# A change to a kernel

A Trainium2 kernel in Tile for eight cores. Each change is traced through the code before it is run; then its result is given, and at the end why.

## The inputs

From the reference program:

~~~python
kernel_name = 'mk_vit_tower_d1_tok_img768_r4_5b4ac8'
~~~

The reference program's inputs, by name, type and shape, before any split over the cores:

~~~text
x: bfloat16 [64, 3, 224, 224]
L0_tok_W_lin: bfloat16 [192, 768]
L0_tok_b_lin: bfloat16 [192]
L0_tok_cls_token: bfloat16 [1, 192]
L0_attn_Wq: bfloat16 [192, 192]
L0_attn_bq: bfloat16 [192]
L0_attn_Wk: bfloat16 [192, 192]
L0_attn_bk: bfloat16 [192]
L0_attn_Wv: bfloat16 [192, 192]
L0_attn_bv: bfloat16 [192]
L0_ffn_posembed: bfloat16 [16, 192]
L0_ffn_pos_w: bfloat16 [192, 192]
L0_ffn_pos_b: bfloat16 [192]
L0_ffn_gate_w: bfloat16 [192, 192]
L0_ffn_gate_b: bfloat16 [192]
L0_ffn_eg_w: bfloat16 [16, 96, 192]
L0_ffn_eu_w: bfloat16 [16, 96, 192]
L0_ffn_ed_w: bfloat16 [16, 192, 192]
L0_ffn_sg_w: bfloat16 [192, 384]
L0_ffn_su_w: bfloat16 [192, 384]
L0_ffn_sd_w: bfloat16 [384, 192]
L0_ffn_ln_g: bfloat16 [192]
L0_ffn_ln_b: bfloat16 [192]
L0_ffn_m1_w: bfloat16 [192, 192]
L0_ffn_m1_b: bfloat16 [192]
L0_ffn_m2_w: bfloat16 [192, 192]
L0_ffn_m2_b: bfloat16 [192]
~~~

## The kernel

This version passes the check below.

~~~python
import math
import concourse.bass as bass
import concourse.tile as tile
from concourse import mybir
from concourse.masks import make_identity
F32 = mybir.dt.float32
BF = mybir.dt.bfloat16
I32 = mybir.dt.int32
I16 = mybir.dt.int16
ALU = mybir.AluOpType
ACT = mybir.ActivationFunctionType
D = 192
C = 96
NIMG = 8
TOK = 197
T = NIMG * TOK
NT = T // 128
REM = T - NT * 128
E = 16
NLB = E * REM // 128
L0 = REM
PB = 11
HMAX = 13.9
HSTEP = HMAX / (1 << (PB - 1))
KMID = float(1 << 19)
KHALF = 519000.0
MAGIC = 12582912.0
PSLACK = 1200.0
KBUFS = 5
LANES = 3
XBUFS = 1
ATH = 2000.0
TTH = 4000.0
PTH = 2500.0
def input_shard_spec():
    return {"x": (("core_a", "core_b", "hbm"), None, None, None)}
def _stages(n, keep):
    st = []
    p = 1
    while p < n:
        k = p
        while k >= 1:
            prs = []
            for x in range(n):
                if k == p:
                    ok = (x // k) % 2 == 0
                else:
                    q = x % (2 * p)
                    ok = (q // k) % 2 == 1 and q + k < 2 * p
                if ok and x + k < n:
                    prs.append(x)
            moves = []
            prs = [x for x in prs if x // (2 * p) * 2 * p + p < n]
            if 2 * p > n:
                if k == p // 2:
                    moves = [x for x in prs if x >= keep]
                    prs = [x for x in prs if x < keep]
                elif k == p:
                    prs = [x for x in prs if x < n - p]
                else:
                    prs = [x for x in prs if x + k < n - (p - keep)]
            if prs:
                st.append((k, prs, moves))
            k //= 2
        p *= 2
    live = set(range(keep))
    res = []
    for k, prs, moves in reversed(st):
        both, mx, mn = [], [], []
        after = set(live)
        moves = [x for x in moves if x in live]
        live -= set(moves)
        mvsrc = {x + k for x in moves}
        for x in prs:
            a, b = x in live, (x + k) in live
            if a and b:
                both.append(x)
            elif a:
                mx.append(x)
            elif b:
                mn.append(x)
        for x in both + mx + mn:
            live.add(x)
            live.add(x + k)
        live |= mvsrc
        wrote = set(both) | set(mx) | {x + k for x in both + mn} | set(moves)
        res.append((k, both, mx, mn, sorted(after - wrote), moves))
    return res[::-1]
def _groups(xs):
    xs = sorted(xs)
    runs = []
    for x in xs:
        if runs and runs[-1][0] + runs[-1][1] == x:
            runs[-1][1] += 1
        else:
            runs.append([x, 1])
    def fold(items):
        out = []
        i = 0
        while i < len(items):
            x0, key = items[i]
            n, step = 1, 0
            j = i + 1
            while j < len(items) and items[j][1] == key:
                d = items[j][0] - items[j - 1][0]
                if n == 1:
                    step = d
                elif d != step:
                    break
                n += 1
                j += 1
            out.append((x0, (n, step if n > 1 else 0, key)))
            i = j
        return out
    l1 = fold([(x, r) for x, r in runs])
    l2 = fold(l1)
    res = []
    for x0, (no, so, (nm, sm, r)) in l2:
        res.append((x0, no, so, nm, sm, r))
    return res
STAGES = _stages(D, C)
def _split(both, share):
    n = len(both)
    want = int(n * share + 0.5)
    if want == 0:
        return n
    best = None
    for g in range(max(1, want * 3 // 4), min(n, want * 5 // 4 + 1) + 1):
        cost = len(_groups(both[:n - g])) * 69 + len(_groups(both[n - g:])) * 140 + abs(g - want) * 16
        if best is None or cost < best[0]:
            best = (cost, n - g)
    return best[1]
def _wires(t, g, b, shift=0):
    x0, no, so, nm, sm, r = g
    ap = [list(t.ap[0])]
    if no > 1:
        ap.append([so * b, no])
    if nm > 1:
        ap.append([sm * b, nm])
    ap.append([1, r * b])
    return bass.AP(t.tensor, t.offset + (x0 + shift) * b, ap)
def _plan(share):
    res = []
    for k, both, mx, mn, cp, mv in STAGES:
        nd = _split(both, share) if share > 0 else len(both)
        res.append((k, _groups(both + mx), _groups(both[:nd] + mn), _groups(both[nd:]), _groups(cp), _groups(mv)))
    return res
SHARES = (0.0, 0.15, 0.3, 0.45)
PLANS = {s: _plan(s) for s in SHARES}
def _gsize(gs):
    return sum(g[1] * g[3] * g[5] for g in gs)
def _cost(pl, b):
    k, gmx, gmn, ggp, gcp, gmv = pl
    dve = sum(70 + 1.04 * b * _gsize([g]) for g in gmx + gmn)
    pool = sum(250 + 4.48 * b * _gsize([g]) for g in ggp)
    return dve, pool
class _Meter:
    def __init__(self, eng, key, load):
        self._eng, self._key, self._load = eng, key, load
        self._fs = None
    _done = {}
    @staticmethod
    def _sorts(x):
        return x.tensor.name.startswith(("K_", "KF", "KL"))
    def __getattr__(self, name):
        fn = getattr(self._eng, name)
        def call(*a, **k):
            o = k["out"] if "out" in k else a[0]
            n = 1
            for s in o.shape[1:]:
                n *= s
            if self._key == "T":
                lhs = a[1]
                c = 30 + n / 1.4 * (4 if lhs.dtype == F32 else 1)
            elif self._key == "P":
                c = 110 + n * (2.24 if name == "tensor_tensor" else 1.07)
            elif self._key == "A":
                c = 70 + 0.83 * n + (300 if "accum_out" in k else 0)
                fs = a[2] if len(a) > 2 else None
                if fs in (ACT.Exp, ACT.Silu) and fs != self._fs:
                    self._fs = fs
                    c += 1300
            else:
                c = 70 + 1.04 * n
            if name == "tensor_tensor" and k.get("op") == ALU.pow:
                c += 350
            ld = self._load
            start = ld[self._key]
            if not self._sorts(o):
                for x in list(a[1:]) + [v for q, v in k.items() if q != "out"]:
                    t = getattr(x, "tensor", None)
                    if t is not None and not self._sorts(x):
                        when, who = self._done.get(t.name, (0.0, None))
                        if who not in (None, self._key):
                            start = max(start, when + 100)
            ld[self._key] = start + c
            self._done[o.tensor.name] = (ld[self._key], self._key)
            return fn(*a, **k)
        return call
NST = len(STAGES)
def kernel(tc, ins, outs):
    nc = tc.nc
    out = outs[0]
    _Meter._done = {}
    busy = {"D": 0.0, "A": 0.0, "T": 0.0, "P": 0.0}
    V, A, P, PE_ = (_Meter(e, k, busy) for e, k in ((nc.vector, "D"), (nc.scalar, "A"), (nc.gpsimd, "P"), (nc.tensor, "T")))
    QA = nc.scalar
    from contextlib import ExitStack
    with ExitStack() as es:
        cp = es.enter_context(tc.sbuf_pool(name="const", bufs=1))
        wk = es.enter_context(tc.sbuf_pool(name="work", bufs=2))
        pp = es.enter_context(tc.psum_pool(name="ps", bufs=1))
        def ps(tag, shape, dt=F32, bufs=1):
            return pp.tile(shape, dt, name=tag, tag=tag, bufs=bufs)
        lp = es.enter_context(tc.sbuf_pool(name="left", bufs=1))
        pre_es = ExitStack()
        pre = pre_es.enter_context(tc.sbuf_pool(name="pre", bufs=1))
        ident = cp.tile([128, 128], BF, name="ident")
        make_identity(nc, ident[:])
        def warm(n):
            wps = ps("w", [128, 4, 128], F32, 2)
            for i in range(n):
                PE_.matmul(wps[:, i % 4, :], ident[:], ident[:], start=True, stop=True)
        warm(16)
        identf = cp.tile([128, 128], F32, name="identf")
        V.tensor_copy(out=identf[:], in_=ident[:])
        def load(name, shape, src, eng=None, dt=BF, pool=None):
            t = (pool or cp).tile(shape, dt, name=name)
            (eng or nc.sync).dma_start(out=t[:], in_=src)
            return t
        x = ins["x"]
        isq = 1.0 / math.sqrt(D)
        Xs = {}
        def loadx(n):
            X = wk.tile([C, 16 + 14 * 224], BF, name="X", bufs=XBUFS)
            Xs[n] = X
            P.memset(X[:, 0:16], 0.0)
            for c in range(3):
                src = x[n, c, :, :].rearrange("(pi si) w -> si pi w", si=16)
                nc.sync.dma_start(out=X[c * 16:c * 16 + 16, 16:].rearrange("p (a w) -> p a w", w=224), in_=src)
                nc.sync.dma_start(
                    out=X[48 + c * 16:64 + c * 16, 16:].rearrange("p (a w) -> p a w", w=224)[:, :, 0:216],
                    in_=src[:, :, 8:224],
                )
        kc = "(c p) f -> p c f"
        wl_nat = load("wl_nat", [C, 2, 768], ins["L0_tok_W_lin"].rearrange(kc, p=C), pool=pre)
        bc = cp.tile([33, D], BF, name="bc")
        V.memset(bc[:], 0.0)
        QA.dma_start(out=bc[0:1, :], in_=ins["L0_tok_b_lin"].rearrange("(o f) -> o f", o=1))
        QA.dma_start(out=bc[32:33, :], in_=ins["L0_tok_cls_token"][:, :])
        aux = cp.tile([33, 99], BF, name="aux")
        V.memset(aux[:], 0.0)
        V.memset(aux[0:1, 1:99], 1.0)
        V.memset(aux[32:33, 0:1], 1.0)
        wkvT = cp.tile([C + 1, 2, 2 * D], F32, name="wkvT")
        bkv = pre.tile([C + 1, 2 * D], BF, name="bkv")
        QA.dma_start(out=bkv[C:C + 1, 0:D], in_=ins["L0_attn_bk"].rearrange("(o f) -> o f", o=1))
        QA.dma_start(out=bkv[C:C + 1, D:2 * D], in_=ins["L0_attn_bv"].rearrange("(o f) -> o f", o=1))
        V.tensor_copy(out=wkvT[C:C + 1, 1, :], in_=bkv[C:C + 1, :])
        wkn = load("wkn", [C, 2, D], ins["L0_attn_Wk"].rearrange(kc, p=C), QA, pool=pre)
        wvn = load("wvn", [C, 2, D], ins["L0_attn_Wv"].rearrange(kc, p=C), QA, pool=pre)
        wq1b = pre.tile([C, 2, D + 1], BF, name="wq1b")
        QA.dma_start(out=wq1b[:, :, 0:D], in_=ins["L0_attn_Wq"].rearrange(kc, p=C))
        with nc.allow_non_contiguous_dma(reason="bias column"):
            QA.dma_start(out=wq1b[:, :, D:D + 1], in_=ins["L0_attn_bq"].rearrange("(c p o) -> p c o", p=C, o=1))
        loadx(0)
        wq1 = cp.tile([C, 2, D + 1], F32, name="wq1")
        P.tensor_copy(out=wq1[:], in_=wq1b[:])
        wT = cp.tile([C, 8, D], BF, name="wT")
        for c in range(2):
            p = ps("pa", [C, 8, C], BF, 3)
            v = wl_nat[:, c, :].rearrange("p (cs h s) -> p s h cs", h=2, s=8)
            wl_r = pre.tile([C, 8, 2, 48], BF, name="wl_r", bufs=2)
            for h in range(2):
                V.tensor_copy(out=wl_r[:, :, h, :], in_=v[:, :, h, :])
            for s in range(8):
                PE_.transpose(p[:, s, :], wl_r[:, s, :, :].rearrange("p h c -> p (h c)"), ident[0:C, 0:C])
            V.tensor_copy(out=wT[:, :, c * C:(c + 1) * C], in_=p[:])
        for wi, wn in enumerate((wkn, wvn)):
            p = ps("pa", [C, 2, D], BF, 3)
            for dc in range(2):
                for ec in range(2):
                    PE_.transpose(p[:, dc, ec * C:(ec + 1) * C], wn[:, ec, dc * C:(dc + 1) * C], ident[0:C, 0:C])
            V.tensor_copy(out=wkvT[0:C, :, wi * D:(wi + 1) * D], in_=p[:])
        warm(32)
        nhalf = cp.tile([128, 1], F32, name="nhalf")
        V.memset(nhalf[:], -0.5)
        first_aggr, last_aggr, last_patch = [None], [None], [None]
        def ln_multi(srcs, eps):
            res = []
            for src, m in srcs:
                st = wk.tile([128, 6], F32, name="st", bufs=4)
                mv = wk.tile([128, 2], F32, name="mv", bufs=4)
                rs = wk.tile([128, 1], F32, name="rs", bufs=4)
                nb = wk.tile([128, 1], F32, name="nb", bufs=4)
                V.bn_stats(st[0:m, :], src)
                last_aggr[0] = V.bn_aggr(mv[0:m, :], st[0:m, :])
                if first_aggr[0] is None:
                    first_aggr[0] = 0
                elif first_aggr[0] == 0:
                    first_aggr[0] = last_aggr[0]
                res.append((m, mv, rs, nb))
            yield
            for m, mv, rs, nb in res:
                P.tensor_scalar(out=rs[0:m, :], in0=mv[0:m, 1:2], scalar1=eps, scalar2=None, op0=ALU.add)
                P.tensor_tensor(out=rs[0:m, :], in0=rs[0:m, :], in1=nhalf[0:m, :], op=ALU.pow)
                P.tensor_scalar(out=nb[0:m, :], in0=mv[0:m, 0:1], scalar1=rs[0:m, :], scalar2=-1.0, op0=ALU.mult, op1=ALU.mult)
            yield
            return [(rs, nb) for m, mv, rs, nb in res]
        hnTs, codes, h2s, hbs, hls, K0s, KFs = {}, {}, {}, {}, {}, {}, {}
        code0 = []
        last_dma = [None]
        kf_live = []
        posts = []
        def PARTS(t):
            return [(0, NLB)] if t < 0 else [(0, E)]
        def rows_of(t):
            return REM if t < 0 else 128
        def pieces(g0, m):
            res = []
            a = g0
            while a < g0 + m:
                if a < L0:
                    t, c, e = -1, a, L0
                else:
                    t = (a - L0) // 128
                    c, e = (a - L0) % 128, L0 + (t + 1) * 128
                e = min(e, g0 + m)
                res.append((t, c, a - g0, e - a))
                a = e
            return res
        def slot(t):
            if t not in hnTs:
                nr = rows_of(t)
                sfx = "L" if t < 0 else ""
                nb = 1 if t < 0 else 4
                hnTs[t] = wk.tile([C + 1, 2, nr], F32, name="hnT" + sfx, bufs=nb)
                P.memset(hnTs[t][C:C + 1, 1, :], 1.0)
                if t >= 0:
                    codes[t] = wk.tile([nr, D], I32, name="code", bufs=nb)
                h2s[t] = wk.tile([nr, D], F32, name="h2t" + sfx, bufs=1 if t < 0 else 7)
        def image(n):
            if n not in Xs:
                loadx(n)
                yield
            X = Xs[n]
            xnT = wk.tile([C + 1, 2, TOK], F32, name="xnT", bufs=1)
            P.memset(xnT[C:C + 1, 1, :], 1.0)
            hps = [ps("h", [99, D], F32, 2) for _ in range(2)]
            kvs = []
            for k in range(2):
                m = 99 - k
                t0 = 99 * k
                hp = hps[k]
                PE_.matmul(hp[0:m, :], aux[:, k:99], bc[:], start=True, stop=False)
                for s in range(8):
                    o = s + 16 * t0
                    last_patch[0] = PE_.matmul(hp[0:m, :], X[:, o:o + 16 * (m - 1) + 1:16], wT[:, s, :], start=False, stop=(s == 7))
                yield
            if n == 0:
                img0.append(last_patch[0])
            yield
            if n + 1 < NIMG and XBUFS > 1:
                loadx(n + 1)
            MT = ((99, 0), (98, 99))
            lns = yield from ln_multi([(hps[k][0:m, :], m) for k, (m, t0) in enumerate(MT)], 1e-5)
            xns = []
            for k, (m, t0) in enumerate(MT):
                xn = wk.tile([99, D], F32, name="xn", tag="xhn", bufs=2)
                rs, nb = lns[k]
                A.activation(xn[0:m, :], hps[k][0:m, :], ACT.Identity, bias=nb[0:m, :], scale=rs[0:m, :])
                xns.append(xn)
            yield
            tps = []
            for k, (m, t0) in enumerate(MT):
                tp = ps("pa", [C, 2, 100], F32, 3)
                for c in range(2):
                    PE_.transpose(tp[:, c, 0:m], xns[k][0:m, c * C:(c + 1) * C], identf[0:m, 0:m])
                tps.append(tp)
            yield
            for k, (m, t0) in enumerate(MT):
                A.copy(xnT[0:C, :, t0:t0 + m], tps[k][:, :, 0:m])
            yield
            kps = []
            for k, (m, t0) in enumerate(MT):
                kp = ps("pa", [99, 2 * D], F32, 3)
                PE_.matmul(kp[0:m, :], xnT[0:C, 0, t0:t0 + m], wkvT[0:C, 0, :], start=True, stop=False)
                PE_.matmul(kp[0:m, :], xnT[0:C + 1, 1, t0:t0 + m], wkvT[:, 1, :], start=False, stop=True)
                kps.append(kp)
                yield
            for k, (m, t0) in enumerate(MT):
                kv = wk.tile([99, 2 * D], F32, name="kv", bufs=2)
                A.copy(kv[0:m, :], kps[k][0:m, :])
                kvs.append(kv)
            yield
            KV = ps("pa", [C, 2, D], F32, 3)
            for ec in range(2):
                for k in range(2):
                    m = 99 - k
                    PE_.matmul(KV[:, ec, :], kvs[k][0:m, ec * C:(ec + 1) * C], kvs[k][0:m, D:2 * D], start=(k == 0), stop=(k == 1))
            yield
            KVs = wk.tile([C, 2, D], F32, name="KVs", bufs=1)
            A.activation(KVs[:], KV[:], ACT.Copy, scale=isq)
            yield
            Mp = ps("pa", [C + 1, 2, D], F32, 3)
            for dc in range(2):
                for ec in range(2):
                    PE_.matmul(Mp[0:C + dc, dc, :], wq1[:, ec, dc * C:dc * C + C + dc], KVs[:, ec, :], start=(ec == 0), stop=(ec == 1))
            yield
            M = wk.tile([C + 1, 2, D], F32, name="M", bufs=1)
            A.copy(M[0:C, 0, :], Mp[0:C, 0, :])
            A.copy(M[:, 1, :], Mp[:, 1, :])
            yield
            for k in range(2):
                m = 99 - k
                t0 = 99 * k
                hp = hps[k]
                PE_.matmul(hp[0:m, :], xnT[0:C, 0, t0:t0 + m], M[0:C, 0, :], start=False, stop=False, skip_group_check=True)
                PE_.matmul(hp[0:m, :], xnT[:, 1, t0:t0 + m], M[:, 1, :], start=False, stop=True, skip_group_check=True)
                yield
            lns = yield from ln_multi([(hps[k][0:m, :], m) for k, (m, t0) in enumerate(MT)], 1e-5)
            hns, h2l, cds, tps = [], [], [], []
            for k, (m, t0) in enumerate(MT):
                for t, c, o, l in pieces(n * TOK + t0, m):
                    slot(t)
                rs, nb = lns[k]
                hn = wk.tile([99, D], F32, name="hn", tag="xhn", bufs=2)
                A.activation(hn[0:m, :], hps[k][0:m, :], ACT.Identity, bias=nb[0:m, :], scale=rs[0:m, :])
                h2 = wk.tile([99, D], F32, name="h2", bufs=2)
                A.copy(h2[0:m, :], hps[k][0:m, :])
                hns.append(hn)
                h2l.append(h2)
            yield
            for k, (m, t0) in enumerate(MT):
                cd = wk.tile([99, D], I32, name="cd", bufs=2)
                A.activation(cd[0:m, :], hns[k][0:m, :], ACT.Copy, scale=1.0 / HSTEP, bias=float(1 << (PB - 1)))
                tp = ps("pa", [C, 2, 100], F32, 3)
                for c in range(2):
                    PE_.transpose(tp[:, c, 0:m], hns[k][0:m, c * C:(c + 1) * C], identf[0:m, 0:m])
                cds.append(cd)
                if n == 0 and k == 0:
                    code0.append(cd)
                tps.append(tp)
            yield
            for k, (m, t0) in enumerate(MT):
                for t, c, o, l in pieces(n * TOK + t0, m):
                    A.copy(hnTs[t][0:C, :, c:c + l], tps[k][:, :, o:o + l])
                    if t >= 0:
                        nc.sync.dma_start(out=codes[t][c:c + l, :], in_=cds[k][o:o + l, :])
                    last_dma[0] = nc.sync.dma_start(out=h2s[t][c:c + l, :], in_=h2l[k][o:o + l, :])
            yield
        def drain(g):
            for _ in g:
                pass
        done_img = [1]
        img0 = []
        drain(image(0))
        patch0 = img0[0]
        with tc.issue_after(patch0.ins):
            posb = pre.tile([1, D], BF, name="posb")
            QA.dma_start(out=posb[:], in_=ins["L0_ffn_pos_b"].rearrange("(o f) -> o f", o=1))
            pemb = load("pemb", [E, D], ins["L0_ffn_posembed"][:, :], QA, pool=pre)
            posw = load("posw", [C, 2, D], ins["L0_ffn_pos_w"].rearrange(kc, p=C), QA, pool=pre)
            gatew = pre.tile([C + 1, 2, D], BF, name="gatew")
            QA.dma_start(out=gatew[0:C, :, :], in_=ins["L0_ffn_gate_w"].rearrange(kc, p=C))
            QA.dma_start(out=gatew[C:C + 1, 1, :], in_=ins["L0_ffn_gate_b"].rearrange("(o f) -> o f", o=1))
            ones1 = cp.tile([1, 128], BF, name="ones1")
            V.memset(ones1[:], 1.0)
            p = ps("w", [C, 2, E], BF, 2)
            for c in range(2):
                PE_.transpose(p[:, c, :], pemb[:, c * C:(c + 1) * C], ident[0:E, 0:E])
            pembT = pre.tile([C, 2, E], BF, name="pembT")
            V.tensor_copy(out=pembT[:], in_=p[:])
            pl = ps("w", [E, D], F32, 2)
            for c in range(2):
                PE_.matmul(pl[:], pembT[:, c, :], posw[:, c, :], start=(c == 0), stop=False)
            PE_.matmul(pl[:], ones1[0:1, 0:E], posb[:], start=False, stop=True)
            pmx = pre.tile([E, 1], F32, name="pmx")
            V.reduce_max(pmx[:], pl[:], axis=mybir.AxisListType.X)
            V.tensor_scalar(out=pmx[:], in0=pmx[:], scalar1=-1.0, scalar2=None, op0=ALU.mult)
            pe = pre.tile([E, D], F32, name="pe")
            psm = pre.tile([E, 1], F32, name="psm")
            A.activation(pe[:], pl[:], ACT.Exp, bias=pmx[:], accum_out=psm[:])
            V.reciprocal(psm[:], psm[:])
            V.tensor_scalar(out=pe[:], in0=pe[:], scalar1=psm[:], scalar2=None, op0=ALU.mult)
            pt = ps("w", [C, 2, E], F32, 2)
            for c in range(2):
                PE_.transpose(pt[:, c, :], pe[:, c * C:(c + 1) * C], identf[0:E, 0:E])
            peT = cp.tile([C + 1, 2, E], F32, name="peT")
            V.memset(peT[C:C + 1, :, :], 1.0)
            V.tensor_copy(out=peT[0:C, :, :], in_=pt[:])
            gbr = pre.tile([1, D], BF, name="gbr")
            QA.dma_start(out=gbr[:], in_=ins["L0_ffn_gate_b"].rearrange("(o f) -> o f", o=1))
            gm = pre.tile([C, 1], F32, name="gm")
            V.tensor_reduce(gm[:], gatew[0:C, :, :].rearrange("p c f -> p (c f)"), axis=mybir.AxisListType.X, op=ALU.max, apply_absolute_value=True)
            gmT = ps("w", [1, C], F32, 2)
            PE_.transpose(gmT[:], gm[:], identf[0:C, 0:C])
            g1 = pre.tile([1, 2], F32, name="g1")
            V.tensor_reduce(g1[:, 0:1], gmT[:], axis=mybir.AxisListType.X, op=ALU.max)
            V.tensor_reduce(g1[:, 1:2], gbr[:], axis=mybir.AxisListType.X, op=ALU.max, apply_absolute_value=True)
            V.scalar_tensor_tensor(out=g1[:, 0:1], in0=g1[:, 0:1], scalar=HMAX, in1=g1[:, 1:2], op0=ALU.mult, op1=ALU.add)
            V.tensor_scalar(out=g1[:, 0:1], in0=g1[:, 0:1], scalar1=1.0 / KHALF, scalar2=1e-20, op0=ALU.mult, op1=ALU.max)
            onesf = pre.tile([1, 128], F32, name="onesf")
            V.memset(onesf[:], 1.0)
            gpb = ps("w", [128, 1], F32, 2)
            PE_.matmul(gpb[:], onesf[:], g1[:, 0:1], start=True, stop=True)
            isc = cp.tile([128, 1], F32, name="isc")
            V.tensor_scalar(out=isc[:], in0=gpb[:], scalar1=1.0 / (1 << PB), scalar2=None, op0=ALU.mult)
            ks = pre.tile([128, 1], F32, name="ks")
            V.reciprocal(ks[:], gpb[:])
            V.tensor_scalar(out=peT[:], in0=peT[:], scalar1=ks[0:C + 1, :], scalar2=None, op0=ALU.mult)
            magic = cp.tile([1, 2 * D], BF, name="magic")
            V.memset(magic[:], MAGIC + KMID)
            rep = pre.tile([REM, E, REM], BF, name="rep")
            V.tensor_copy(out=rep[:], in_=ident[0:REM, 0:REM].unsqueeze(1).broadcast_to([REM, E, REM]))
        gwh = cp.tile([C + 1, 2, E, D], BF, name="gwh")
        gwl = cp.tile([C + 1, 2, E, D], BF, name="gwl")
        def gate_weights():
            for e in range(0, E, 4):
                for c in range(2):
                    q = C + c
                    f = pre.tile([C + 1, 4, D], F32, name="gwf", bufs=8)
                    V.tensor_tensor(
                        out=f[0:q],
                        in0=gatew[0:q, c, :].unsqueeze(1).broadcast_to([q, 4, D]),
                        in1=peT[0:q, c, e:e + 4].unsqueeze(2).broadcast_to([q, 4, D]),
                        op=ALU.mult,
                    )
                    A.copy(gwh[0:q, c, e:e + 4, :], f[0:q])
                    eng = P if c else V
                    eng.tensor_tensor(out=gwl[0:q, c, e:e + 4, :], in0=f[0:q], in1=gwh[0:q, c, e:e + 4, :], op=ALU.subtract)
        def kgen_left():
            hnT = hnTs[-1]
            hb = wk.tile([C + 1, 2, 128], BF, name="hb", bufs=6)
            P.tensor_copy(out=hb[0:C, :, 0:REM], in_=hnT[0:C, :, :])
            hbs[-1] = hb
            K = lp.tile([128, D, NLB], I32, name="KL", bufs=3)
            K0s[(-1, 0)] = K
            lT = pre.tile([C + 1, 2, E, REM], F32, name="lT")
            for c in range(2):
                q = C + c
                V.tensor_tensor(
                    out=lT[0:q, c, :, :],
                    in0=hnT[0:q, c, :].unsqueeze(1).broadcast_to([q, E, REM]),
                    in1=peT[0:q, c, :].unsqueeze(2).broadcast_to([q, E, REM]),
                    op=ALU.mult,
                )
            lh = pre.tile([C + 1, 2, E, REM], BF, name="lh")
            ll = pre.tile([C + 1, 2, E, REM], BF, name="ll")
            for c in range(2):
                q = C + c
                A.copy(lh[0:q, c], lT[0:q, c])
                V.tensor_tensor(out=ll[0:q, c], in0=lT[0:q, c], in1=lh[0:q, c], op=ALU.subtract)
            cf = pre.tile([REM, 2, D], BF, name="cf")
            V.tensor_copy(out=cf[:, 0, :], in_=code0[0][0:REM, :])
            V.tensor_tensor(out=cf[:, 1, :], in0=code0[0][0:REM, :], in1=cf[:, 0, :], op=ALU.subtract)
            lrow = pre.tile([128, NLB, D], I32, name="lrow")
            for j in range(NLB):
                cc = slice(j * 128, j * 128 + 128)
                cps = ps("w", [128, D], F32, 2)
                for c in range(2):
                    PE_.matmul(cps[:], rep[:].rearrange("p e r -> p (e r)")[:, cc], cf[:, c, :], start=(c == 0), stop=(c == 1))
                A.copy(lrow[:, j, :], cps[:])
                kp = ps("pa", [128, 2, D], F32, 3)
                for c in range(2):
                    q = C + c
                    for w in (lh, ll):
                        PE_.matmul(kp[:, 0, :], w[0:q, c].rearrange("p e r -> p (e r)")[:, cc], gatew[0:q, c, :], start=(c == 0 and w is lh), stop=False)
                PE_.matmul(kp[:, 0, :], ones1[:], magic[:, 0:D], start=False, stop=True)
                V.scalar_tensor_tensor(
                    out=K[:, :, j], in0=kp[:, 0, :].bitcast(I32), scalar=PB, in1=lrow[:, j, :],
                    op0=ALU.logical_shift_left, op1=ALU.bitwise_or)
        kgen_left()
        with tc.issue_after(first_aggr[0].ins):
            gate_weights()
        with tc.issue_after(last_dma[0].ins):
            egw = load("egw", [C, E, D], ins["L0_ffn_eg_w"].rearrange("e p f -> p e f"))
            euw = load("euw", [C, E, D], ins["L0_ffn_eu_w"].rearrange("e p f -> p e f"))
            edw = cp.tile([C, 2, E, D], BF, name="edw")
            for c in range(2):
                nc.sync.dma_start(out=edw[:, c, :, :], in_=ins["L0_ffn_ed_w"][:, c * C:(c + 1) * C, :].rearrange("e p f -> p e f"))
            sgw = load("sgw", [C, 2, 2 * D], ins["L0_ffn_sg_w"].rearrange(kc, p=C))
            suw = load("suw", [C, 2, 2 * D], ins["L0_ffn_su_w"].rearrange(kc, p=C))
            sdw = load("sdw", [C, 4, D], ins["L0_ffn_sd_w"].rearrange(kc, p=C))
            m1w = load("m1w", [C, 2, D], ins["L0_ffn_m1_w"].rearrange(kc, p=C), pool=pre)
            m2w = cp.tile([C + 1, 2, D], BF, name="m2w")
            nc.sync.dma_start(out=m2w[0:C, :, :], in_=ins["L0_ffn_m2_w"].rearrange(kc, p=C))
            nc.sync.dma_start(out=m2w[C:C + 1, 1, :], in_=ins["L0_ffn_m2_b"].rearrange("(o f) -> o f", o=1))
            lng = cp.tile([C, 2], BF, name="lng")
            lnb = cp.tile([C, 2], BF, name="lnb")
            m1b = cp.tile([C, 2], BF, name="m1b")
            with nc.allow_non_contiguous_dma(reason="per-feature vectors"):
                nc.sync.dma_start(out=lng[:], in_=ins["L0_ffn_ln_g"].rearrange("(c p) -> p c", p=C))
                nc.sync.dma_start(out=lnb[:], in_=ins["L0_ffn_ln_b"].rearrange("(c p) -> p c", p=C))
                nc.sync.dma_start(out=m1b[:], in_=ins["L0_ffn_m1_b"].rearrange("(c p) -> p c", p=C))
        m1g = cp.tile([C, 2, D], BF, name="m1g")
        for c in range(2):
            V.tensor_scalar(out=m1g[:, c, :], in0=m1w[:, c, :], scalar1=lng[:, c:c + 1], scalar2=None, op0=ALU.mult)
        m1bias = cp.tile([C, 2], F32, name="m1bias")
        pb = ps("w", [C, 2], F32, 2)
        for mc in range(2):
            for c in range(2):
                PE_.matmul(pb[:, mc:mc + 1], m1w[:, c, mc * C:(mc + 1) * C], lnb[:, c:c + 1], start=(c == 0), stop=(c == 1))
        V.tensor_tensor(out=m1bias[:], in0=pb[:], in1=m1b[:], op=ALU.add)
        pre_es.close()
        sp = es.enter_context(tc.sbuf_pool(name="sort", bufs=1))
        def kgen(t, pi):
            e0, B = PARTS(t)[pi]
            hnT = hnTs[t]
            if pi == 0:
                hb = wk.tile([C + 1, 2, 128], BF, name="hb", bufs=6)
                hl = wk.tile([C + 1, 2, 128], BF, name="hl", bufs=2)
                P.memset(hb[C:C + 1, 1, :], 1.0)
                P.memset(hl[C:C + 1, 1, :], 0.0)
                A.copy(hb[0:C, :, :], hnT[0:C, :, :])
                yield
                P.tensor_tensor(out=hl[0:C, :, :], in0=hnT[0:C, :, :], in1=hb[0:C, :, :], op=ALU.subtract)
                hbs[t] = hb
                hls[t] = hl
                yield
            hb, hl = hbs[t], hls[t]
            K = sp.tile([128, D, B], I32, name="K0", bufs=1)
            K0s[(t, pi)] = K
            kps = {}
            for i in range(0, B + 4, 2):
                if i < B:
                    kp = ps("pa", [128, 2, D], F32, 3)
                    e = e0 + i
                    for c in range(2):
                        q = C + c
                        for a, w in ((hb, gwh), (hb, gwl), (hl, gwh)):
                            PE_.matmul(kp[:], a[0:q, c, :], w[0:q, c, e:e + 2, :], start=(c == 0 and a is hb and w is gwh), stop=False)
                    PE_.matmul(kp[:], ones1[:], magic[:], start=False, stop=True)
                    kps[i] = kp
                j = i - 2
                cb = codes[t][:].unsqueeze(2).broadcast_to([128, D, 2])
                if 0 <= j < B:
                    pk = kps.pop(j)
                    pv = pk[:].rearrange("p b w -> p w b")
                    if t <= 0:
                        V.scalar_tensor_tensor(
                            out=K[:, :, j:j + 2], in0=pk[:].bitcast(I32).rearrange("p b w -> p w b"), scalar=PB, in1=cb,
                            op0=ALU.logical_shift_left, op1=ALU.bitwise_or)
                    else:
                        A.activation(K[:, :, j:j + 2], pv, ACT.Copy, scale=float(1 << PB), bias=-MAGIC * (1 << PB))
                j = i - 4
                if 0 <= j < B and t > 0:
                    P.tensor_tensor(out=K[:, :, j:j + 2], in0=K[:, :, j:j + 2], in1=cb, op=ALU.add)
                yield
        def step(g, n):
            for _ in range(n):
                if g is None:
                    return None
                try:
                    next(g)
                except StopIteration:
                    return None
            return g
        def sort(t, pi, share):
            left = t < 0
            B = PARTS(t)[pi][1]
            src = K0s.pop((t, pi))
            for si in range(NST):
                best = SHARES[0]
                if share():
                    alone = len(active) < 2
                    for s in SHARES[1:]:
                        cd, cpl = _cost(PLANS[s][si], B)
                        if busy["P"] + cpl <= busy["D"] + (0.8 * cd - 300 if alone else cd + PSLACK):
                            best = s
                k, gmx, gmn, ggp, gcp, gmv = PLANS[best][si]
                if si == NST - 1:
                    while kf_live:
                        if step(posts[0], 1) is None:
                            posts.pop(0)
                    kf_live.append(t)
                    dst = sp.tile([128, C, B], I32, name="KF", bufs=1)
                elif left:
                    dst = lp.tile([128, D, B], I32, name="KL", bufs=3)
                else:
                    dst = sp.tile([128, D, B], I32, name="K", bufs=KBUFS)
                sf = src[:].bitcast(F32)
                df = dst[:].bitcast(F32)
                si_, di_ = src[:], dst[:]
                for g in ggp:
                    P.tensor_tensor(out=_wires(di_, g, B, k), in0=_wires(si_, g, B), in1=_wires(si_, g, B, k), op=ALU.add)
                for g in gmx:
                    V.tensor_tensor(out=_wires(df, g, B), in0=_wires(sf, g, B), in1=_wires(sf, g, B, k), op=ALU.max)
                last = t == NT - 1 and len(active) < 2
                for gl, sh in ((gcp, 0), (gmv, k)):
                    for g in gl:
                        if last:
                            V.tensor_copy(out=_wires(df, g, B), in_=_wires(sf, g, B, sh))
                        else:
                            A.copy(_wires(df, g, B), _wires(sf, g, B, sh))
                for g in gmn:
                    V.tensor_tensor(out=_wires(df, g, B, k), in0=_wires(sf, g, B), in1=_wires(sf, g, B, k), op=ALU.min)
                for g in ggp:
                    o = _wires(di_, g, B, k)
                    P.tensor_tensor(out=o, in0=o, in1=_wires(di_, g, B), op=ALU.subtract)
                src = dst
                if si == NST - 1:
                    KFs[(t, pi)] = dst
                yield
        def post(t):
            left = t < 0
            nrow = rows_of(t)
            cols = slice(0, L0) if left else slice(L0 + t * 128, L0 + t * 128 + 128)
            hb = hbs.pop(t)
            fast = t == NT - 1
            W, WB = ("pa", 3) if fast else ("w", 2)
            if fast:
                y = ps("h", [128, D], F32, 2)
                fl = [sp.tile([128, D, E], I32, name="K", bufs=KBUFS)[:].rearrange("p a b -> p (a b)").bitcast(BF) for _ in range(2)]
                sa, su = (fl[0][0:C, o:o + 512].rearrange("p (a b) -> p a b", b=128) for o in (5120, 5632))
            else:
                y = ps("y", [128, D], F32, 1)
                sa = wk.tile([C, 4, 128], BF, name="sa", bufs=1)
                su = wk.tile([C, 4, 128], BF, name="su", tag="su", bufs=1)
            spl = []
            for wi, ww in enumerate((sgw, suw)):
                sps = ps(W, [C, 4, 128], F32, WB)
                for mc in range(4):
                    for c in range(2):
                        PE_.matmul(sps[:, mc, 0:nrow], ww[:, c, mc * C:(mc + 1) * C], hb[0:C, c, 0:nrow], start=(c == 0), stop=(c == 1))
                spl.append(sps)
                yield
            for wi, sps in enumerate(spl):
                A.activation((sa, su)[wi][:, :, 0:nrow], sps[:, :, 0:nrow], (ACT.Silu, ACT.Copy)[wi])
                yield
            P.tensor_tensor(out=sa[:, :, 0:nrow], in0=sa[:, :, 0:nrow], in1=su[:, :, 0:nrow], op=ALU.mult)
            yield
            for mc in range(4):
                PE_.matmul(y[0:nrow, :], sa[:, mc, 0:nrow], sdw[:, mc, :], start=(mc == 0), stop=False)
            for pi, (ee, B) in enumerate(PARTS(t)):
                NE = E if left else B
                while (t, pi) not in KFs:
                    yield
                KF = KFs.pop((t, pi))
                nk = wk.tile([128, E], F32, name="nk")
                P.tensor_scalar(out=nk[:, 0:B], in0=KF[:, 0, :], scalar1=isc[:], scalar2=-1.0, op0=ALU.mult, op1=ALU.mult)
                yield
                if fast:
                    ex, hq = (fl[0][:, o:o + C * E].rearrange("p (a b) -> p a b", b=E) for o in (0, C * E))
                    uT = fl[0][0:C, 2 * C * E:2 * C * E + E * 128]
                else:
                    ex = wk.tile([128, C, E], BF, name="ex", bufs=1)
                    hq = wk.tile([128, C, E], BF, name="hq", tag="hq", bufs=1)
                    uT = wk.tile([C, E * 128], BF, name="uT", bufs=1)
                sm = wk.tile([128, E], F32, name="sm")
                rb = wk.tile([128, E], BF, name="rb")
                groups = [slice(0, 8), slice(8, 16)] if fast else [slice(0, B)]
                for gs in groups:
                    nb_ = gs.stop - gs.start
                    for b in range(gs.start, gs.stop):
                        A.activation(ex[:, :, b], KF[:, :, b], ACT.Exp, bias=nk[:, b:b + 1], scale=isc[:], accum_out=sm[:, b:b + 1])
                        if b % 2 == 1 and not fast:
                            yield
                    V.tensor_scalar(out=KF[:, :, gs], in0=KF[:, :, gs], scalar1=(1 << PB) - 1, scalar2=None, op0=ALU.bitwise_and)
                    V.reciprocal(sm[:, gs], sm[:, gs])
                    V.tensor_copy(out=rb[:, gs], in_=sm[:, gs])
                    if not fast:
                        yield
                    A.activation(hq[:, :, gs], KF[:, :, gs], ACT.Copy, scale=HSTEP, bias=-HSTEP * (1 << (PB - 1)))
                    if gs is groups[-1]:
                        kf_live.pop()
                        if fast:
                            A.activation(fl[1][0:C, 1536:1537], nk[0:C, 0:1], ACT.Silu)
                    V.tensor_tensor(out=ex[:, :, gs], in0=ex[:, :, gs], in1=rb[:, gs].unsqueeze(1).broadcast_to([128, C, nb_]), op=ALU.mult)
                    if fast:
                        V.tensor_tensor(out=ex[:, :, gs], in0=ex[:, :, gs], in1=hq[:, :, gs], op=ALU.mult)
                    else:
                        yield
                        for i in range(4):
                            w4 = slice(24 * i, 24 * i + 24)
                            P.tensor_tensor(out=ex[:, w4, gs], in0=ex[:, w4, gs], in1=hq[:, w4, gs], op=ALU.mult)
                            yield
                tpl = []
                for b0 in range(0, B, 8):
                    w = min(8, B - b0)
                    tp = ps(W, [C, 8, 128], BF, WB)
                    for j in range(w):
                        PE_.transpose(tp[:, j, :], ex[:, :, b0 + j], ident[:])
                    tpl.append((b0, w, tp))
                    yield
                for i, (b0, w, tp) in enumerate(tpl):
                    if fast and i == 0:
                        V.tensor_copy(out=uT[:, b0 * 128:(b0 + w) * 128], in_=tp[:, 0:w, :].rearrange("p a b -> p (a b)"))
                    else:
                        A.copy(uT[:, b0 * 128:(b0 + w) * 128], tp[:, 0:w, :].rearrange("p a b -> p (a b)"))
                    yield
                gps, avs, sgs = {}, {}, {}
                idle = False
                for e in range(NE + 3):
                    if e < NE:
                        gp = ps(W, [C, 4, 128], F32, WB)
                        for wi, ww in enumerate((egw, euw)):
                            for mc in range(2):
                                PE_.matmul(gp[:, 2 * wi + mc, 0:nrow], ww[:, ee + e, mc * C:(mc + 1) * C], uT[:, e * nrow:(e + 1) * nrow], start=True, stop=True)
                        gps[e] = gp
                    if 1 <= e <= NE:
                        gp = gps.pop(e - 1)
                        idle = not active
                        if fast:
                            sg, av_ = (fl[1][0:C, o:o + 256].rearrange("p (a b) -> p a b", b=128) for o in (256 * (e % 3), 768 + 256 * (e % 3)))
                        else:
                            sg = wk.tile([C, 2, 128], BF, name="sg", bufs=3)
                        A.activation(sg[:, :, 0:nrow], gp[:, 0:2, 0:nrow], ACT.Silu)
                        if fast:
                            uu = gp[:, 2:4, :]
                        else:
                            uu = wk.tile([C, 2, 128], BF, name="uu", bufs=3)
                            if idle:
                                V.tensor_copy(out=uu[:, :, 0:nrow], in_=gp[:, 2:4, 0:nrow])
                            else:
                                A.copy(uu[:, :, 0:nrow], gp[:, 2:4, 0:nrow])
                        sgs[e - 1] = (sg, uu)
                    lag = 1 if fast else 2
                    if lag <= e <= NE + lag - 1:
                        sg, uu = sgs.pop(e - lag)
                        av = av_ if fast else wk.tile([C, 2, 128], BF, name="av", bufs=3)
                        (V if fast or idle else P).tensor_tensor(out=av[:, :, 0:nrow], in0=sg[:, :, 0:nrow], in1=uu[:, :, 0:nrow], op=ALU.mult)
                        avs[e - lag] = av
                    if e >= 3:
                        av = avs.pop(e - 3)
                        for mc in range(2):
                            PE_.matmul(y[0:nrow, :], av[:, mc, 0:nrow], edw[:, mc, ee + e - 3, :], start=False, stop=(ee + e - 3 == E - 1 and mc == 1))
                    yield
            yield
            ((rs, nb),) = yield from ln_multi([(y[0:nrow, :], nrow)], 1e-6)
            z = wk.tile([128, D], BF, name="z", bufs=1)
            A.activation(z[0:nrow, :], y[0:nrow, :], ACT.Identity, bias=nb[0:nrow, :], scale=rs[0:nrow, :])
            yield
            tp = ps(W, [C, 2, 128], BF, WB)
            for c in range(2):
                PE_.transpose(tp[:, c, 0:nrow], z[0:nrow, c * C:(c + 1) * C], ident[0:nrow, 0:nrow])
            yield
            zT = wk.tile([C, 4, 128], BF, name="zT", tag="su", bufs=1)[:, 0:2, :]
            A.copy(zT[:, :, 0:nrow], tp[:, :, 0:nrow])
            yield
            mp = ps(W, [C, 2, 128], F32, WB)
            sT = wk.tile([C + 1, 2, 128], BF, name="sT", bufs=1)
            P.memset(sT[C:C + 1, 1, :], 1.0)
            for mc in range(2):
                for c in range(2):
                    PE_.matmul(mp[:, mc, 0:nrow], m1g[:, c, mc * C:(mc + 1) * C], zT[:, c, 0:nrow], start=(c == 0), stop=(c == 1))
            yield
            for mc in range(2):
                A.activation(sT[0:C, mc, 0:nrow], mp[:, mc, 0:nrow], ACT.Silu, bias=m1bias[:, mc:mc + 1])
            yield
            op = ps(W, [128, D], F32, WB)
            PE_.matmul(op[0:nrow, :], sT[0:C, 0, 0:nrow], m2w[0:C, 0, :], start=True, stop=False)
            PE_.matmul(op[0:nrow, :], sT[:, 1, 0:nrow], m2w[:, 1, :], start=False, stop=True)
            yield
            ob = wk.tile([128, D], BF, name="ob", bufs=1)
            V.tensor_tensor(out=ob[0:nrow, :], in0=op[0:nrow, :], in1=h2s[t][:], op=ALU.add)
            yield
            every = wk.tile([128, 8, D], BF, name="every", tag="hq", bufs=1)
            with tc.collective(replica_groups=[list(range(8))], shared_outs=[every[0:nrow]], sems=1) as cc:
                (recv,) = cc.sems
                cc.remote_dma_broadcast_einops(every[0:nrow], ob[0:nrow, :], remote_sem=recv, repeat="R p f -> S p R f")
                cc.wait_inc(recv, 16, acquire=[every[0:nrow]])
            of = out[:, :, :].rearrange("(r n) t f -> r (n t) f", r=8)
            nc.sync.dma_start(out=of[:, cols, :].rearrange("r p f -> p r f"), in_=every[0:nrow])
            yield
        units = [(t, pi) for t in range(NT) for pi in range(len(PARTS(t)))]
        ready = set()
        def prep_all():
            for i, (t, pi) in enumerate(units):
                need = -(-(L0 + (t + 1) * 128) // TOK)
                while done_img[0] < need:
                    n = done_img[0]
                    done_img[0] += 1
                    yield from image(n)
                while i > 0 and units[i - 1] in K0s:
                    yield
                yield from kgen(t, pi)
                ready.add((t, pi))
        active = {}
        share = lambda: True
        active[(-1, 0)] = sort(-1, 0, lambda: False)
        prg = prep_all()
        half = NST // LANES
        tail_post = []
        nxt = 0
        since = 0
        ET = mybir.EngineType
        ORDER = {ET.PE, ET.Activation, ET.DVE, ET.Pool}
        def room():
            return busy["A"] < busy["D"] + ATH and busy["T"] < busy["D"] + TTH and busy["P"] < busy["D"] + PTH
        while active or posts or nxt < len(units) or not tail_post:
            if nxt < len(units) and len(active) < LANES and (since >= half or nxt == 0 or not active):
                u = units[nxt]
                if (since >= NST // 2 + 2 and len(active) < 2) or not active:
                    while u not in ready:
                        prg = step(prg, 1)
                if u in ready:
                    if nxt == 0:
                        es.enter_context(tc.manual_schedule(engines=ORDER))
                    active[u] = sort(*u, share)
                    nxt += 1
                    since = 0
            since += 1
            if nxt == len(units) and not tail_post and list(active) in ([], [(NT - 1, 0)]):
                tail_post.append(1)
                posts.append(post(NT - 1))
            for u in list(active) + ([None] if len(active) < LANES else []):
                for q in "ATP":
                    busy[q] = max(busy[q], busy["D"])
                if u is not None:
                    step(active[u], 1)
                    if u in KFs:
                        step(active.pop(u), 1)
                        if u[0] < NT - 1:
                            posts.append(post(u[0]))
                if nxt == 0 or not active or room():
                    prg = step(prg, 1)
                for _ in range(2 if active else 1):
                    if posts and (not active or room() or (nxt == len(units) and len(active) < 2)):
                        if step(posts[0], 1) is None:
                            posts.pop(0)
                        if len(posts) > 1 and tail_post and step(posts[1], 1) is None:
                            posts.pop(1)
~~~

## The check

Each version is built for the chip and then run in the instruction-level simulator with its race detector on. The run must end, and the outputs must be finite and agree with the reference within bounds. A version can fail by a data race, a semaphore race, a deadlock, NaN or inf, wrong values, a read of memory that it has not written, or a refusal by the build. The simulator fills memory that was never written with NaN and refuses most reads of bytes that still belong to an earlier tile. Tile gives a tile its slot at its first write; tiles of one tag take their slots in the order in which the code first writes them, while other ready work may be reordered; a deadlock over slots is found when the kernel is built.

## Change 1, to the kernel above

~~~diff
--- before.py
+++ after.py
@@ -194,7 +194,8 @@
                         if who not in (None, self._key):
                             start = max(start, when + 100)
             ld[self._key] = start + c
-            self._done[o.tensor.name] = (ld[self._key], self._key)
+            for x in [o] + ([k["accum_out"]] if "accum_out" in k else []):
+                self._done[x.tensor.name] = (ld[self._key], self._key)
             return fn(*a, **k)
         return call
 NST = len(STAGES)
@@ -286,8 +287,15 @@
         nhalf = cp.tile([128, 1], F32, name="nhalf")
         V.memset(nhalf[:], -0.5)
         first_aggr, last_aggr, last_patch = [None], [None], [None]
+        active = {}
+        def soon(*xs):
+            for _ in range(8):
+                if not active or all(_Meter._done.get(x.tensor.name, (0.0, 0))[0] < busy["D"] + 200 for x in xs):
+                    break
+                yield
         def ln_multi(srcs, eps):
             res = []
+            yield from soon(*(s for s, m in srcs))
             for src, m in srcs:
                 st = wk.tile([128, 6], F32, name="st", bufs=4)
                 mv = wk.tile([128, 2], F32, name="mv", bufs=4)
@@ -756,6 +764,7 @@
                         A.activation(ex[:, :, b], KF[:, :, b], ACT.Exp, bias=nk[:, b:b + 1], scale=isc[:], accum_out=sm[:, b:b + 1])
                         if b % 2 == 1 and not fast:
                             yield
+                    yield from soon(sm[:, gs])
                     V.tensor_scalar(out=KF[:, :, gs], in0=KF[:, :, gs], scalar1=(1 << PB) - 1, scalar2=None, op0=ALU.bitwise_and)
                     V.reciprocal(sm[:, gs], sm[:, gs])
                     V.tensor_copy(out=rb[:, gs], in_=sm[:, gs])
@@ -852,6 +861,7 @@
             PE_.matmul(op[0:nrow, :], sT[0:C, 0, 0:nrow], m2w[0:C, 0, :], start=True, stop=False)
             PE_.matmul(op[0:nrow, :], sT[:, 1, 0:nrow], m2w[:, 1, :], start=False, stop=True)
             yield
+            yield from soon(op[0:nrow, :])
             ob = wk.tile([128, D], BF, name="ob", bufs=1)
             V.tensor_tensor(out=ob[0:nrow, :], in0=op[0:nrow, :], in1=h2s[t][:], op=ALU.add)
             yield
@@ -876,7 +886,6 @@
                     yield
                 yield from kgen(t, pi)
                 ready.add((t, pi))
-        active = {}
         share = lambda: True
         active[(-1, 0)] = sort(-1, 0, lambda: False)
         prg = prep_all()
@@ -902,8 +911,8 @@
                     since = 0
             since += 1
             if nxt == len(units) and not tail_post and list(active) in ([], [(NT - 1, 0)]):
-                tail_post.append(1)
-                posts.append(post(NT - 1))
+                tail_post.append(post(NT - 1))
+                posts.append(tail_post[0])
             for u in list(active) + ([None] if len(active) < LANES else []):
                 for q in "ATP":
                     busy[q] = max(busy[q], busy["D"])
@@ -916,8 +925,8 @@
                 if nxt == 0 or not active or room():
                     prg = step(prg, 1)
                 for _ in range(2 if active else 1):
-                    if posts and (not active or room() or (nxt == len(units) and len(active) < 2)):
+                    if posts and (not active or room()):
                         if step(posts[0], 1) is None:
                             posts.pop(0)
-                        if len(posts) > 1 and tail_post and step(posts[1], 1) is None:
-                            posts.pop(1)
+                        if len(posts) > 1 and tail_post and posts[0] is not tail_post[0] and step(tail_post[0], 1) is None:
+                            posts.remove(tail_post[0])
~~~

### Trace

1. Hunks in order.
- `_Meter.call`: `_done` now also records the `accum_out` tensor. Build-time bookkeeping only.
- `active = {}` moves up. `soon` is new. `ln_multi` yields through it before `bn_stats`; this touches how long the PSUM tags `h` and `y` are held.
- `post`: `soon(sm[:, gs])` sits between the Exp activations and the DVE work; this touches `ex`, `sm`, `KF`.
- `post`: `soon(op[0:nrow, :])` comes before `ob`; this touches PSUM `W`.
- The old `active = {}` goes.
- `tail_post` holds the generator instead of 1.
- The step rule for posts loses its end clause, and the second stepped post becomes `tail_post[0]` in place of `posts[1]`.

2. New names. `soon` reads `x.tensor.name` from `hps[k][0:m, :]`, `y[0:nrow, :]`, `sm[:, gs]` and `op[0:nrow, :]`. These are the same kind of slice that `call` names through `o.tensor.name`. `_Meter._done` is a class dict, reset at the top of `kernel`. Keys not found give 0.0, which is below `busy["D"] + 200`. `accum_out` is given as `psm[:]` or `sm[:, b:b+1]`, both slices. The hunks themselves write no new instruction, operand, tile or semaphore; they change the order of emission.

3. Is `active` one object everywhere? `soon`, `sort`, `post` and the main loop all close over the local of `kernel`. With the second assignment gone, `active[(-1, 0)] = sort(...)` fills that same dict. `drain(image(0))` runs with it empty, so `if not active ... break` leaves at once and the first and second `ln_multi` of image 0 are as before.

4. Can `soon` spin forever? `for _ in range(8)` bounds it to 8 yields. Its callers that step in a closed loop are `while u not in ready: prg = step(prg, 1)` and `while kf_live: step(posts[0], 1)`. In both, the busy figures may stand still, yet the ninth step goes on. The bound closes this.

5. Does the last-stage loop in `sort` still find the right post? `kf_live` holds t from the last stage until `kf_live.pop()` in `post(t)`. The main loop appends `post(u[0])` as soon as `u in KFs`, before another sort is stepped. For unit NT-1 = 11, the posts before the tail are stepped strictly as `posts[0]`, so that loop reaches the owner of KF before the tail. The new yields before the KF mask only make it take up to 8 more steps. KF has `bufs=1`, and its next first write is emitted after the old reads of KF were emitted.

6. The tail bookkeeping. The tail is appended when `nxt == len(units)` and only (11, 0), or nothing, is active, so every other post is already listed and the tail is last. Suppose posts = [post(9), post(10), tail]. Formerly `posts[1]`, that is post(10), was stepped beside post(9), sharing its `bufs=1` tags; now the tail is. The tail runs the shared-expert part and stops at `while (t, pi) not in KFs: yield`.

Could the tail finish while two others remain, so that `posts.remove` raises ValueError on a second call? KF of 11 needs `kf_live` empty, hence post(10) past its KF, hence post(9) popped. When the tail ends there is at most [post(10)], and `len(posts) > 1` is false. If post(10) ends first, posts is [tail], again length 1. The remove is met at most once.

7. Tail against post(10) in shared tags. At the earliest, post(10) stands at the yield after the `ex`·`rb` product when KF 11 is made. It then needs 4 Pool products, 2 transposes and 2 copies: its expert loop starts at step 9. The tail takes `nk`, groups with the first transpose, a second transpose and two copies: its loop starts at step 6. So the tail may lead by 3 steps.

The shared one-slot tags are `z`, `su` (as `zT`), `sT`, `ob` and `hq` (as `every`). `z` is written by ACT and last read by PE one step later, before the other's write at lead 3. `sT` spans memset, Silu and matmul over three steps, the last before a write three steps on.

With other leads the later writer may be emitted between. Then does a cycle arise? An ACT write of `z` waits on the other's PE transposes, which need only the earlier ACT write; a Pool memset of `sT` waits on PE matmuls fed by ACT and by the other's own, earlier Pool memset. No return edge appears. `every` is emitted in the same order on all eight cores, since the meter depends on no data. Post(10)'s own `hq` is read three steps into its products, long before the tail's `every`.

8. PSUM. `w` has two slots and is used after setup only by non-fast posts, stepped one at a time now. Holding `op` for up to 8 more steps blocks nobody. `pa` and `h` are used by the tail only after all units are started, so images and `kgen` are over. `hps` held longer inside an image is harmless: images are sequential in `prep_all`. Banks and accumulation groups are unchanged.

9. Slots under a changed pace. `K` has 5 slots: the tail's `fl[0]` takes one at its Silu write while one sort holds about two; `fl[1]` is first written after sort 11 ends. `h2t` has 7: image 4 touches tile 7, which needs tile 0's slot, and post(0) may be a few steps later through the added yields.

Would a blocked copy into `h2s[7]` close a loop? It is the last DMA piece of image 4 on sync. The slot is freed by a DVE add in post(0), which rests on PE, ACT and Pool work. The copies of `codes` for tiles 5 to 7 stand before it in the code. Behind it comes `loadx(5)`, wanted only when prep reaches unit 7, far after post(0). Thus a stall is possible, a cycle not shown. `st`, `mv`, `rs`, `nb` have four slots: image 2 plus a post 1, or two posts 2. `nk`, `sm` and `rb` have two for post and tail.

10. The removed clause `nxt == len(units) and len(active) < 2`. Can posts starve? With `active` non-empty the sort advances each trip; when it empties, `not active` lets posts step. The while loop ends.

11. Weighing. The edits move emission points and keep all data edges, which Tile orders with its own semaphores. The share choice in `sort` may shift with `busy`, but every plan in `PLANS` computes the same stage. The riskiest place is the tail beside post(10) in the one-slot tags, closed by `while kf_live` and by each waiter's independence in step 7. A slot deadlock from the new pace stays the main residual risk; the forecast is a pass.

Verdict before the run: it passes the check (chance of passing: 87 in 100).

### Result

The version passed the check.

## Why change 1 passed

A near version deadlocked:

~~~text
concourse.bass_interp.DeadlockException: Deadlock detected!
Tile y_9040 (needed by I-9141, InstMatmult from kernel.py::199) is waiting for a slot of tag 'y' (without tag= or offset=, a tile's tag is its name) of pool 'ps' (bufs=1); all of that tag's slots are held by y_8777.
If the tiles on a line above must be live at the same time, raise bufs= for their tag or give some of them another tag.
Core 0, ins I-9142, InstMatmult from kernel.py::199 deadlocked waiting for instruction I-9141, InstMatmult from kernel.py::199 to start in instruction I-9142
[cut]
~~~

From that version to this one:

~~~diff
--- before.py
+++ after.py
@@ -912,6 +912,6 @@
             since += 1
             if nxt == len(units) and not tail_post and list(active) in ([], [(NT - 1, 0)]):
-                tail_post.append(1)
-                posts.append(post(NT - 1))
+                tail_post.append(post(NT - 1))
+                posts.append(tail_post[0])
             for u in list(active) + ([None] if len(active) < LANES else []):
                 for q in "ATP":
@@ -929,4 +929,4 @@
                         if step(posts[0], 1) is None:
                             posts.pop(0)
-                        if len(posts) > 1 and tail_post and step(posts[1], 1) is None:
-                            posts.pop(1)
+                        if len(posts) > 1 and tail_post and posts[0] is not tail_post[0] and step(tail_post[0], 1) is None:
+                            posts.remove(tail_post[0])
~~~

The weakest place is the end of the run, when several posts are listed. A non-fast post does `y = ps("y", [128, D], F32, 1)`: one slot, held from its first `sdw` matmul until `z` has read it. The tail takes `ps("h", [128, D], F32, 2)` instead, so it alone can run beside another post.

The near version stepped `posts[1]`. With two non-fast posts ahead of the tail, that is a second non-fast post. The message fits: `y_9040` waits while `y_8777` holds the only slot of tag 'y', a tag only non-fast posts use. I-9142 waits behind I-9141. PE is in `ORDER`, so it follows emitted order; the holder's remaining expert matmuls likely stand behind I-9141, and the slot never frees. Which two posts they were is not printed.

Here `step(tail_post[0], 1)`, guarded by `posts[0] is not tail_post[0]`, pairs `posts[0]` only with the tail.

The first kernel also has `posts[1]`. Why it passes is not shown. Its `(nxt == len(units) and len(active) < 2)` can hold at most from the trip in which the last sort but one ends, so it gives the earlier posts at most six steps without `room()` before the tail is listed; the `soon` yields, which the first kernel lacks, also change the pace of the posts.

The deciding rule, one slot per live tile under in-order PE, comes from the code and the message.

On a chip. No chip run of this version is shown, and a pass in the simulator leaves that open.

The trace in hindsight. The forecast was right. Step 6 decided it: it saw that `posts[1]` could be post(10) beside post(9) and that the tail now takes its place. It then checked only `posts.remove`. Neither it nor step 7 names tag `y`, the slot that deadlocked nearby; step 8 puts the tail on `h` without drawing the link.

Step 7, "read three steps into its products", is loose: `for i in range(4)` yields after each product, so the last read of `hq` comes three steps after the first product, which is the fourth step from the yield that step 7 counts from. The conclusion stands.

The expert loops starting at steps 9 and 6, image 4 reaching tile 7, and `loadx(5)` at unit 7 recount correctly. Step 9 left the `h2t` and `K` pacing open; the pass shows no cycle there in the build.

To carry over. When a host-side loop interleaves generators that emit onto an in-order engine, check, for every pair it can step together, whether both hold a tile of the same `bufs=1` tag, and identify the partner by object rather than list position.
